# A change to a kernel

A Trainium2 kernel in raw Bass. Each change is traced through the code before it is run; then its result is given, and at the end why.

## The inputs

From the reference program:

~~~python
kernel_name = 'mk_adj_preln_d1_adj_r2_53883b'
_drawn_inputs = setup_inputs
def setup_inputs(seed: int=0):
    np.random.seed(seed)
    _w = jnp.asarray
    def _rec_inputs():
        import jax
        import jax.numpy as jnp
        _gk = jax.random.key(seed)
        x = 8.953e-05 + 1 * jax.random.normal(jax.random.fold_in(_gk, 1), (5000, 64), jnp.float32)
        _w = (1.0 + jnp.arange(5000, dtype=jnp.float32)) ** (-0.5)
        _w = _w / _w.mean()
        _pij = jnp.clip(0.0032 * _w[:, None] * _w[None, :], 0.0, 1.0)
        _a = jax.random.uniform(jax.random.fold_in(_gk, 2), (5000, 5000)) < _pij
        _a = jnp.logical_or(_a, jnp.eye(5000, dtype=bool))
        _af = _a.astype(jnp.float32)
        _af = _af * jax.random.uniform(jax.random.fold_in(_gk, 3), (5000, 5000), jnp.float32, 0.05, 1)
        adj = _af
        return (x, adj)
    x, adj = _rec_inputs()
    def _L0_gnn_setup():
        import jax, jax.numpy as jnp
        import numpy as np
        N = 5000
        F = 64
        H = 64
        EPS = 1e-07
        key = jax.random.key(seed)
        k1, k2, k3, k4, k5 = jax.random.split(key, 5)
        x = jax.random.normal(k1, (N, F), dtype=jnp.float32)
        adj_matrix = jax.random.uniform(k2, (N, N), dtype=jnp.float32)
        num_neighbors = jax.random.uniform(k3, (N,), dtype=jnp.float32)
        fc_w = jax.random.normal(k4, (H, 2 * F), dtype=jnp.float32) / np.sqrt(2 * F)
        fc_b = jax.random.normal(k5, (H,), dtype=jnp.float32) * 0.01
        return {'x': x, 'adj_matrix': adj_matrix, 'num_neighbors': num_neighbors, 'fc_w': fc_w, 'fc_b': fc_b}
    _L0_gnn_all = _L0_gnn_setup()
    _L0_gnn_in = {k: v for k, v in _L0_gnn_all.items() if k in ('num_neighbors', 'fc_w', 'fc_b')}
    del _L0_gnn_all
    return {'x': x, 'adj': adj, 'L0_gnn_num_neighbors': _L0_gnn_in['num_neighbors'], 'L0_gnn_fc_w': _L0_gnn_in['fc_w'], 'L0_gnn_fc_b': _L0_gnn_in['fc_b']}
def setup_inputs(seed=0):
    import zlib
    import numpy as np
    out = dict(_drawn_inputs(seed))
    spreads = {}
    factors = {}
    for name, (base, spread) in spreads.items():
        noise = np.random.default_rng([zlib.crc32(name.encode()), seed]).standard_normal(out[name].shape)
        drawn = base * np.exp(spread * noise) if base else spread * noise
        out[name] = jnp.asarray(drawn.astype(out[name].dtype))
    for name, factor in factors.items():
        out[name] = (out[name] * factor).astype(out[name].dtype)
    return out
~~~

## The kernel

This version passes the check below.

~~~python
from contextlib import ExitStack
import numpy as np
import concourse.bass as bass
from concourse import mybir
ALU = mybir.AluOpType
ACT = mybir.ActivationFunctionType
F32 = mybir.dt.float32
F32R = mybir.dt.float32r
AX_X = mybir.AxisListType.X
P = 128
BANK = 512
BANK_TILES = BANK // P
RAW = 6
SPLITS = RAW - 1
HALVES = 3
PEEL = (9, 15, 9)
ROUND = 8
LN_EPS = 1e-5
DIV_EPS = 1e-7
def gnn_layer(nc, x, adj_t, num_neighbors, fc_t, fc_b, out):
    N, F = x.shape
    CH = N // P
    REM = N - CH * P
    TILES = CH + 1
    assert 0 < REM <= 32 and TILES % ROUND == 0 and all((CH - k) % RAW == 0 for k in PEEL) and 2 * F == P
    GROUPS = [(0, 16, 0), (16, 16, 4), (32, 8, 2)]
    G = len(GROUPS)
    assert sum(g[1] for g in GROUPS) == TILES
    WIDE = GROUPS[0][1] * P
    ROUNDS = TILES // ROUND
    SUMS_AT = HALVES - 1
    TRANSPOSE_AT = {1 + 2 * r: r for r in range(ROUNDS)}
    HT_AT = {c + HALVES: r for c, r in TRANSPOSE_AT.items()}
    SELF_AT = {c + 2: r for c, r in TRANSPOSE_AT.items()}
    SELF_OUT_AT = {c + HALVES: r for c, r in SELF_AT.items()}
    NEIGHBOR_AT = [{}, {5: 0, 9: 1}, {2: 2, 3: 3}]
    FINISH_AT = [{c + HALVES: r for c, r in k.items()} for k in NEIGHBOR_AT]
    def cols(g):
        t0, tiles, _ = GROUPS[g]
        return t0 * P, min(N, (t0 + tiles) * P) - t0 * P
    def banks(g):
        w = cols(g)[1]
        return [(GROUPS[g][2] + b, b * BANK, min(BANK, w - b * BANK)) for b in range(-(-w // BANK))]
    def split_index(q, s):
        return q * SPLITS + s
    def half_slot(s):
        return s % HALVES
    def half_slot_free(n, s):
        last = [s - d for d in range(1, RAW + 1) if (s - d) % RAW != SPLITS and half_slot((s - d) % RAW) == half_slot(s)][0]
        return n + (last - s) + 1
    with ExitStack() as ctx:
        def sb(name, shape, dt=F32):
            return ctx.enter_context(nc.sbuf_tensor(name, shape, dt))
        def sem(name):
            return ctx.enter_context(nc.semaphore(name))
        raw = [sb(f"raw{s}", [P, WIDE]) for s in range(RAW)]
        hi = [sb(f"hi{s}", [P, WIDE], F32R) for s in range(HALVES)]
        lo = [sb(f"lo{s}", [P, WIDE], F32R) for s in range(HALVES)]
        adj_rem = sb("adj_rem", [REM, WIDE])
        x_sb = sb("x_sb", [P, TILES, F])
        h_sb = sb("h_sb", [P, TILES, F])
        square = sb("square", [P, TILES, F])
        self_sb = sb("self_sb", [P, TILES, F])
        h_parts = sb("h_parts", [P, TILES, 2, F], F32R)
        w_split = [sb(f"w_split{s}", [P, 2 * F], F32R) for s in range(SPLITS)]
        w_plain = sb("w_plain", [P, 2 * F])
        w_rem = sb("w_rem", [REM, 2 * F])
        ht = [sb(f"ht{i}", [F + 1, ROUND * P]) for i in range(2)]
        sums = sb("sums", [P, WIDE])
        prod = sb("prod", [P, ROUND * F])
        w_self = sb("w_self", [F + 1, F])
        w_nbr = sb("w_nbr", [2 * F, F])
        nn = sb("nn", [P, TILES])
        rnn = sb("rnn", [P, TILES])
        ident = sb("ident", [P, P])
        mean = sb("mean", [P, TILES])
        var = sb("var", [P, TILES])
        std = sb("std", [P, TILES])
        rstd = sb("rstd", [P, TILES])
        psum = [ctx.enter_context(nc.psum_tensor(f"bank{b}", [P, BANK], F32)) for b in range(8)]
        T_BANKS, S_BANK, Y_BANK = (2, 3), 0, [1, 1, 0, 1, 0]
        x_cleared = sem("x_cleared")
        x_loaded = [sem("x_loaded_first"), sem("x_loaded_rest")]
        nn_cleared = sem("nn_cleared")
        nn_loaded = sem("nn_loaded")
        weights_loaded = sem("weights_loaded")
        raw_loaded = [sem(f"raw_loaded{s}") for s in range(RAW)]
        rem_loaded = sem("rem_loaded")
        ln_dve = sem("ln_dve")
        ln_act = sem("ln_act")
        ident_cleared = sem("ident_cleared")
        ident_ready = sem("ident_ready")
        ones_ready = sem("ones_ready")
        h_hi_done = sem("h_hi_done")
        h_lo_done = sem("h_lo_done")
        plain_cleared = sem("plain_cleared")
        rem_ready = sem("rem_ready")
        staged = sem("staged")
        hi_done = sem("hi_done")
        lo_done = sem("lo_done")
        pe_done = sem("pe_done")
        rem_done = sem("rem_done")
        ht_transposed = sem("ht_transposed")
        ht_copied = sem("ht_copied")
        self_summed = sem("self_summed")
        self_copied = sem("self_copied")
        sums_copied = sem("sums_copied")
        y_ready = sem("y_ready")
        combine = sem("combine")
        out_ready = sem("out_ready")
        stored = sem("stored")
        rnn_chain = sem("rnn_chain")
        table_loaded = sem("table_loaded")
        LN_OPS = 8
        PARTS = [(0, ROUND), (ROUND, TILES)]
        x_main = x[0:CH * P, :].rearrange("(p t) f -> p t f", t=CH)
        nn_main = num_neighbors[0:CH * P].rearrange("(p t) -> p t", t=CH)
        nn_rem = num_neighbors[CH * P:N].rearrange("(p t) -> p t", t=1)
        out_main = out[0:CH * P, :].rearrange("(p t) f -> p t f", t=CH)
        bias_row = fc_b.rearrange("(a f) -> a f", a=1)
        def bcast(v):
            return v.unsqueeze(2).to_broadcast([P, v.shape[1], F])
        def steps(eng, g, step, between=None):
            for c in range(PEEL[g]):
                n = g * CH + c
                step(c, n, n // RAW, n % RAW)
                if between is not None:
                    between(c)
            with eng.Fori(0, (CH - PEEL[g]) // RAW) as it:
                for j in range(RAW):
                    c0 = PEEL[g] + j
                    n0 = g * CH + c0
                    step(it * RAW + c0, it * RAW + n0, it + n0 // RAW, n0 % RAW)
        def started(n, back):
            return not isinstance(n, int) or n >= back
        block = ctx.enter_context(nc.Block())
        @block.sync
        def _(sp):
            def load(g):
                c0, w = cols(g)
                def step(c, n, q, s):
                    if started(n, RAW):
                        if s < SPLITS:
                            sp.wait_ge(lo_done, split_index(q - 1, s) + 1)
                        else:
                            sp.wait_ge(pe_done, n - RAW + 1)
                    k0 = c * P
                    sp.dma_start(raw[s][:, 0:w], adj_t[bass.ds(k0, P), c0:c0 + w]).then_inc(raw_loaded[s], 16)
                return step
            def load_rem(g):
                c0, w = cols(g)
                if g:
                    sp.wait_ge(rem_done, g)
                sp.dma_start(adj_rem[:, 0:w], adj_t[CH * P:N, c0:c0 + w]).then_inc(rem_loaded, 16)
            def store(t0, t1):
                n_rows = min(t1, CH) - t0
                sp.dma_start(out_main[:, t0:t0 + n_rows, :], self_sb[:, t0:t0 + n_rows, :]).then_inc(stored, 16)
            sp.dma_start(x_sb[:, 0:ROUND, :], x_main[:, 0:ROUND, :]).then_inc(x_loaded[0], 16)
            sp.dma_start(x_sb[:, ROUND:CH, :], x_main[:, ROUND:CH, :]).then_inc(x_loaded[1], 16)
            sp.wait_ge(x_cleared, 1)
            sp.dma_start(x_sb[0:REM, CH, :], x[CH * P:N, :]).then_inc(x_loaded[1], 16)
            for g in range(G):
                steps(sp, g, load(g), lambda c, g=g: load_rem(g) if c == PEEL[g] - 1 else None)
                if g:
                    t0, tiles, _ = GROUPS[g - 1]
                    sp.wait_ge(out_ready, (t0 + tiles) // ROUND)
                    store(t0, t0 + tiles)
            t0, tiles, _ = GROUPS[G - 1]
            sp.wait_ge(out_ready, TILES // ROUND)
            store(t0, t0 + tiles)
            sp.dma_start(out[CH * P:N, :], self_sb[0:REM, CH, :]).then_inc(stored, 16)
            sp.wait_ge(stored, 16 * (G + 1))
        @block.gpsimd
        def _(pool):
            nc.gpsimd.memset(ident[:], 0.0).then_inc(ident_cleared, 1)
            pool.wait_ge(ident_cleared, 1)
            nc.gpsimd.affine_select(out=ident[:], in_=ident[:], compare_op=ALU.not_equal, fill=1.0, base=0,
                                    pattern=[[-1, P]], channel_multiplier=1).then_inc(ident_ready, 1)
            pool.wait_ge(plain_cleared, 2)
            pool.wait_ge(h_hi_done, 1)
            pool.wait_ge(h_lo_done, 1)
            def step(c, n, q, s):
                if started(n, RAW):
                    pool.wait_ge(pe_done, n - RAW + 1)
                if s < SPLITS:
                    nc.gpsimd.tensor_copy(w_split[s][:].rearrange("p (a b f) -> p a b f", a=1, b=2),
                                          h_parts[:, bass.ds(c, 1), :, :]).then_inc(staged, 1)
                else:
                    nc.gpsimd.tensor_copy(w_plain[:, 0:F].rearrange("p (a f) -> p a f", a=1),
                                          h_sb[:, bass.ds(c, 1), :]).then_inc(staged, 1)
            def rest_of_h(c):
                if c == ROUND - 1:
                    pool.wait_ge(h_hi_done, 2)
                    pool.wait_ge(h_lo_done, 2)
                    nc.gpsimd.tensor_copy(w_rem[:, 0:F], h_sb[0:REM, CH, :]).then_inc(rem_ready, 1)
            for g in range(G):
                steps(pool, g, step, rest_of_h if g == 0 else None)
        @block.scalar
        def _(act):
            act.wait_ge(nn_cleared, 1)
            nc.scalar.activation(std[:, 0:1], nn[:, 0:1], ACT.Sqrt).then_inc(table_loaded, 1)
            act.wait_ge(table_loaded, 1)
            act.dma_start(nn[:, 0:CH], nn_main).then_inc(nn_loaded, 16)
            act.dma_start(nn[0:REM, CH:TILES], nn_rem).then_inc(nn_loaded, 16)
            act.dma_start(w_self[0:F, :], fc_t[0:F, :]).then_inc(weights_loaded, 16)
            act.dma_start(w_self[F:F + 1, :], bias_row).then_inc(weights_loaded, 16)
            act.dma_start(w_nbr[0:F, :], fc_t[F:2 * F, :]).then_inc(weights_loaded, 16)
            act.dma_start(w_nbr[F:2 * F, :], fc_t[F:2 * F, :]).then_inc(weights_loaded, 16)
            def high(g):
                w = cols(g)[1]
                def step(c, n, q, s):
                    if s == SPLITS:
                        return
                    act.wait_ge(raw_loaded[s], 16 * q + 16)
                    free = half_slot_free(n, s)
                    if not isinstance(free, int) or free > 0:
                        act.wait_ge(pe_done, free)
                    nc.scalar.activation(hi[half_slot(s)][:, 0:w], raw[s][:, 0:w], ACT.Copy).then_inc(hi_done, 1)
                return step
            def ln_square(part):
                t0, t1 = PARTS[part]
                act.wait_ge(ln_dve, LN_OPS * part + 3)
                nc.scalar.activation(square[:, t0:t1, :], h_sb[:, t0:t1, :], ACT.Square).then_inc(ln_act, 1)
            def ln_std(part):
                t0, t1 = PARTS[part]
                act.wait_ge(ln_dve, LN_OPS * part + 5)
                nc.scalar.activation(std[:, t0:t1], var[:, t0:t1], ACT.Sqrt).then_inc(ln_act, 1)
            def split_h(part):
                t0, t1 = PARTS[part]
                act.wait_ge(ln_dve, LN_OPS * (part + 1))
                nc.scalar.activation(h_parts[:, t0:t1, 0, :], h_sb[:, t0:t1, :], ACT.Copy).then_inc(h_hi_done, 1)
            def copy_ht(r):
                for i, b in enumerate(T_BANKS):
                    act.wait_ge(ht_transposed, 2 * r + i + 1)
                    if r >= 2 and i == 0:
                        act.wait_ge(self_summed, r - 1)
                    nc.scalar.activation(ht[r % 2][0:F, i * BANK:(i + 1) * BANK], psum[b][0:F, :],
                                         ACT.Copy).then_inc(ht_copied, 1)
            def copy_sums(g):
                act.wait_ge(rem_done, g + 1)
                if g:
                    act.wait_ge(y_ready, (GROUPS[g - 1][0] + GROUPS[g - 1][1]) // ROUND)
                for b, c0, w in banks(g):
                    nc.scalar.activation(sums[:, c0:c0 + w], psum[b][:, 0:w], ACT.Copy).then_inc(sums_copied, 1)
            ln_square(0)
            ln_std(0)
            split_h(0)
            for g in range(G):
                def between(c, g=g):
                    if g == 0 and 1 <= c <= 3:
                        (ln_square, ln_std, split_h)[c - 1](1)
                    if g and c == SUMS_AT:
                        copy_sums(g - 1)
                    if g == 1 and c in HT_AT:
                        copy_ht(HT_AT[c])
                steps(act, g, high(g), between)
            copy_sums(G - 1)
        @block.vector
        def _(dve):
            nc.vector.memset(x_sb[:, CH, :], 0.0).then_inc(x_cleared, 1)
            nc.vector.memset(nn[:], 1.0).then_inc(nn_cleared, 1)
            for i in range(2):
                nc.vector.memset(ht[i][F:F + 1, :], 1.0).then_inc(ones_ready, 1)
            nc.vector.memset(w_plain[:], 0.0).then_inc(plain_cleared, 1)
            nc.vector.memset(w_rem[:], 0.0).then_inc(plain_cleared, 1)
            def low(g):
                w = cols(g)[1]
                def step(c, n, q, s):
                    if s == SPLITS:
                        return
                    dve.wait_ge(hi_done, split_index(q, s) + 1)
                    i = half_slot(s)
                    nc.vector.tensor_tensor(lo[i][:, 0:w], raw[s][:, 0:w], hi[i][:, 0:w].bitcast(F32),
                                            ALU.subtract).then_inc(lo_done, 1)
                return step
            def invert_neighbors():
                dve.wait_ge(nn_loaded, 32)
                nc.vector.tensor_scalar(nn[:], nn[:], DIV_EPS, None, ALU.add).then_inc(rnn_chain, 1)
                dve.wait_ge(rnn_chain, 1)
                nc.vector.reciprocal(rnn[:], nn[:]).then_inc(rnn_chain, 1)
            def center(part):
                t0, t1 = PARTS[part]
                if part:
                    dve.wait_ge(x_loaded[1], 32)
                else:
                    dve.wait_ge(x_loaded[0], 16)
                nc.vector.tensor_reduce(mean[:, t0:t1], x_sb[:, t0:t1, :], AX_X, ALU.add).then_inc(ln_dve, 1)
                dve.wait_ge(ln_dve, LN_OPS * part + 1)
                nc.vector.tensor_scalar(mean[:, t0:t1], mean[:, t0:t1], 1.0 / F, None, ALU.mult).then_inc(ln_dve, 1)
                dve.wait_ge(ln_dve, LN_OPS * part + 2)
                nc.vector.tensor_tensor(h_sb[:, t0:t1, :], x_sb[:, t0:t1, :], bcast(mean[:, t0:t1]),
                                        ALU.subtract).then_inc(ln_dve, 1)
            def variance(part):
                t0, t1 = PARTS[part]
                dve.wait_ge(ln_act, 2 * part + 1)
                nc.vector.tensor_reduce(var[:, t0:t1], square[:, t0:t1, :], AX_X, ALU.add).then_inc(ln_dve, 1)
                dve.wait_ge(ln_dve, LN_OPS * part + 4)
                nc.vector.tensor_scalar(var[:, t0:t1], var[:, t0:t1], 1.0 / F, LN_EPS, ALU.mult,
                                        ALU.add).then_inc(ln_dve, 1)
            def normalize(part):
                t0, t1 = PARTS[part]
                dve.wait_ge(ln_act, 2 * part + 2)
                nc.vector.reciprocal(rstd[:, t0:t1], std[:, t0:t1]).then_inc(ln_dve, 1)
                dve.wait_ge(ln_dve, LN_OPS * part + 6)
                nc.vector.tensor_tensor(h_sb[:, t0:t1, :], h_sb[:, t0:t1, :], bcast(rstd[:, t0:t1]),
                                        ALU.mult).then_inc(ln_dve, 1)
                dve.wait_ge(ln_dve, LN_OPS * part + 7)
                nc.vector.tensor_scalar(h_sb[:, t0:t1, :], h_sb[:, t0:t1, :], 0.0, None, ALU.max).then_inc(ln_dve, 1)
            def low_h(part):
                t0, t1 = PARTS[part]
                dve.wait_ge(h_hi_done, part + 1)
                nc.vector.tensor_tensor(h_parts[:, t0:t1, 1, :], h_sb[:, t0:t1, :],
                                        h_parts[:, t0:t1, 0, :].bitcast(F32), ALU.subtract).then_inc(h_lo_done, 1)
            def copy_self(r):
                dve.wait_ge(self_summed, r + 1)
                nc.vector.tensor_copy(self_sb[:, r * ROUND:(r + 1) * ROUND, :],
                                      psum[S_BANK][:].rearrange("p (t f) -> p t f", f=F)).then_inc(self_copied, 1)
            def finish(r):
                t = slice(r * ROUND, (r + 1) * ROUND)
                p3 = prod[:].rearrange("p (t f) -> p t f", f=F)
                dve.wait_ge(y_ready, r + 1)
                if r == 0:
                    dve.wait_ge(rnn_chain, 2)
                nc.vector.tensor_tensor(p3, psum[Y_BANK[r]][:].rearrange("p (t f) -> p t f", f=F),
                                        bcast(rnn[:, t]), ALU.mult).then_inc(combine, 1)
                dve.wait_ge(combine, 2 * r + 1)
                dve.wait_ge(self_copied, r + 1)
                nc.vector.tensor_tensor(self_sb[:, t, :], p3, self_sb[:, t, :], ALU.add).then_inc(combine, 1)
                dve.wait_ge(combine, 2 * r + 2)
                nc.vector.scalar_tensor_tensor(self_sb[:, t, :], self_sb[:, t, :], 0.0, x_sb[:, t, :],
                                               ALU.max, ALU.add).then_inc(out_ready, 1)
            center(0)
            variance(0)
            normalize(0)
            low_h(0)
            for g in range(G):
                def between(c, g=g):
                    if g == 0 and c <= 3:
                        (center, variance, normalize, low_h)[c](1)
                    if g == 0 and c == PEEL[g] - 1:
                        invert_neighbors()
                    if g == 1 and c in SELF_OUT_AT:
                        copy_self(SELF_OUT_AT[c])
                    if c in FINISH_AT[g]:
                        finish(FINISH_AT[g][c])
                steps(dve, g, low(g), between)
            finish(GROUPS[G - 1][0] // ROUND)
        @block.tensor
        def _(pe):
            def transpose_h(r):
                if r:
                    pe.wait_ge(ht_copied, 2 * r)
                else:
                    pe.wait_ge(sums_copied, len(banks(0)))
                for i in range(ROUND):
                    t = r * ROUND + i
                    b = T_BANKS[i // BANK_TILES]
                    last = nc.tensor.transpose(psum[b][0:F, (i % BANK_TILES) * P:(i % BANK_TILES + 1) * P],
                                               h_sb[:, t, :], ident[:])
                    if i % BANK_TILES == BANK_TILES - 1:
                        last.then_inc(ht_transposed, 1)
            def self_part(r):
                pe.wait_ge(ht_copied, 2 * (r + 1))
                if r:
                    pe.wait_ge(self_copied, r)
                for i in range(ROUND):
                    last = nc.tensor.matmul(psum[S_BANK][:, i * F:(i + 1) * F],
                                            ht[r % 2][:, i * P:(i + 1) * P], w_self[:], start=True, stop=True)
                last.then_inc(self_summed, 1)
            def neighbor_part(r, g):
                i0 = r * ROUND - GROUPS[g][0]
                before = sum(len(banks(k)) for k in range(g))
                pe.wait_ge(sums_copied, before + min(len(banks(g)), -(-(i0 + ROUND) // BANK_TILES)))
                users = [k for k in range(r) if Y_BANK[k] == Y_BANK[r]]
                if users:
                    pe.wait_ge(combine, 2 * users[-1] + 1)
                for i in range(ROUND):
                    last = nc.tensor.matmul(psum[Y_BANK[r]][:, i * F:(i + 1) * F],
                                            sums[:, (i0 + i) * P:(i0 + i + 1) * P], w_nbr[:], start=True, stop=True)
                last.then_inc(y_ready, 1)
            def remainder(g):
                pe.wait_ge(rem_loaded, 16 * (g + 1))
                for b, c0, w in banks(g):
                    last = nc.tensor.matmul(psum[b][:, 0:w], w_rem[:], adj_rem[:, c0:c0 + w], start=False, stop=True)
                last.then_inc(rem_done, 1)
            def multiply(g):
                def step(c, n, q, s):
                    first = isinstance(c, int) and c == 0
                    pe.wait_ge(staged, n + 1)
                    if s < SPLITS:
                        i = half_slot(s)
                        pe.wait_ge(hi_done, split_index(q, s) + 1)
                        for b, c0, w in banks(g):
                            nc.tensor.matmul(psum[b][:, 0:w], w_split[s][:], hi[i][:, c0:c0 + w],
                                             start=first, stop=False)
                        pe.wait_ge(lo_done, split_index(q, s) + 1)
                        for b, c0, w in banks(g):
                            last = nc.tensor.matmul(psum[b][:, 0:w], w_split[s][:], lo[i][:, c0:c0 + w],
                                                    start=False, stop=False)
                    else:
                        pe.wait_ge(raw_loaded[s], 16 * q + 16)
                        for b, c0, w in banks(g):
                            last = nc.tensor.matmul(psum[b][:, 0:w], w_plain[:], raw[s][:, c0:c0 + w],
                                                    start=first, stop=False)
                    last.then_inc(pe_done, 1)
                return step
            for g in range(G):
                if g == 2:
                    pe.wait_ge(ht_copied, 2 * (TILES // ROUND))
                def between(c, g=g):
                    if g == 1 and c in SELF_AT:
                        self_part(SELF_AT[c])
                    if g == 1 and c in TRANSPOSE_AT:
                        transpose_h(TRANSPOSE_AT[c])
                    if c in NEIGHBOR_AT[g]:
                        neighbor_part(NEIGHBOR_AT[g][c], g - 1)
                steps(pe, g, multiply(g), between)
                if g == 0:
                    pe.wait_ge(rem_ready, 1)
                    pe.wait_ge(ident_ready, 1)
                    pe.wait_ge(ones_ready, 2)
                    pe.wait_ge(weights_loaded, 64)
                remainder(g)
            neighbor_part(GROUPS[G - 1][0] // ROUND, G - 1)
def kernel(x, adj, L0_gnn_num_neighbors, L0_gnn_fc_w, L0_gnn_fc_b):
    import concourse.bacc as _bacc
    from concourse.bass_utils import run_bass_kernel_spmd as _run
    x = np.ascontiguousarray(x)
    n, f = x.shape
    whole = n // P * P
    order = np.concatenate([np.arange(whole).reshape(P, whole // P).T.ravel(), np.arange(whole, n)])
    arrays = {
        "x": x,
        "adj_t": np.ascontiguousarray(np.asarray(adj)[order][:, order].T),
        "num_neighbors": np.ascontiguousarray(L0_gnn_num_neighbors),
        "fc_t": np.ascontiguousarray(np.asarray(L0_gnn_fc_w).T),
        "fc_b": np.ascontiguousarray(L0_gnn_fc_b),
    }
    nc = _bacc.Bacc("TRN2", target_bir_lowering=False, num_devices=1)
    args = [nc.dram_tensor(k, v.shape, mybir.dt.from_np(v.dtype), kind="ExternalInput").ap() for k, v in arrays.items()]
    out = nc.dram_tensor("out", (n, f), F32, kind="ExternalOutput").ap()
    gnn_layer(nc, *args, out)
    r = _run(nc, [arrays], core_ids=[0])
    return r.results[0]["out"]
~~~

## The check

Each version is built for the chip and then run in the instruction-level simulator with its race detector on. The run must end, and the outputs must be finite and agree with the reference within bounds. A version can fail by a data race, a semaphore race, a deadlock, NaN or inf, wrong values, a read of memory that it has not written, or a refusal by the build. The simulator fills memory that was never written with NaN and refuses most reads of bytes that still belong to an earlier tile.

## Change 1, to the kernel above

~~~diff
--- before.py
+++ after.py
@@ -11,9 +11,12 @@
 BANK = 512
 BANK_TILES = BANK // P
 RAW = 6
+PLAIN = 2
 SPLITS = RAW - 1
+EXTRA = PLAIN
 HALVES = 3
-PEEL = (9, 15, 9)
+PEEL = (8, 14, 8)
+LAST = 1
 ROUND = 8
 LN_EPS = 1e-5
 DIV_EPS = 1e-7
@@ -22,18 +25,19 @@
     CH = N // P
     REM = N - CH * P
     TILES = CH + 1
-    assert 0 < REM <= 32 and TILES % ROUND == 0 and all((CH - k) % RAW == 0 for k in PEEL) and 2 * F == P
+    assert 0 < REM <= 32 and TILES % ROUND == 0 and all((CH - k - LAST) % RAW == 0 for k in PEEL) and 2 * F == P
     GROUPS = [(0, 16, 0), (16, 16, 4), (32, 8, 2)]
     G = len(GROUPS)
     assert sum(g[1] for g in GROUPS) == TILES
     WIDE = GROUPS[0][1] * P
     ROUNDS = TILES // ROUND
+    REM_AT = 7
     SUMS_AT = HALVES - 1
     TRANSPOSE_AT = {1 + 2 * r: r for r in range(ROUNDS)}
     HT_AT = {c + HALVES: r for c, r in TRANSPOSE_AT.items()}
     SELF_AT = {c + 2: r for c, r in TRANSPOSE_AT.items()}
-    SELF_OUT_AT = {c + HALVES: r for c, r in SELF_AT.items()}
-    NEIGHBOR_AT = [{}, {5: 0, 9: 1}, {2: 2, 3: 3}]
+    SELF_OUT_AT = {c + 2: r for c, r in SELF_AT.items()}
+    NEIGHBOR_AT = [{}, {5: 0, 9: 1}, {2: 2, 5: 3}]
     FINISH_AT = [{c + HALVES: r for c, r in k.items()} for k in NEIGHBOR_AT]
     def cols(g):
         t0, tiles, _ = GROUPS[g]
@@ -41,12 +45,14 @@
     def banks(g):
         w = cols(g)[1]
         return [(GROUPS[g][2] + b, b * BANK, min(BANK, w - b * BANK)) for b in range(-(-w // BANK))]
+    def plain(n, s):
+        return s == PLAIN or (isinstance(n, int) and n < EXTRA)
     def split_index(q, s):
-        return q * SPLITS + s
+        return q * SPLITS + s - (s > PLAIN) - EXTRA
     def half_slot(s):
-        return s % HALVES
+        return (s - (s > PLAIN)) % HALVES
     def half_slot_free(n, s):
-        last = [s - d for d in range(1, RAW + 1) if (s - d) % RAW != SPLITS and half_slot((s - d) % RAW) == half_slot(s)][0]
+        last = [s - d for d in range(1, RAW + 1) if (s - d) % RAW != PLAIN and half_slot((s - d) % RAW) == half_slot(s)][0]
         return n + (last - s) + 1
     with ExitStack() as ctx:
         def sb(name, shape, dt=F32):
@@ -62,8 +68,8 @@
         square = sb("square", [P, TILES, F])
         self_sb = sb("self_sb", [P, TILES, F])
         h_parts = sb("h_parts", [P, TILES, 2, F], F32R)
-        w_split = [sb(f"w_split{s}", [P, 2 * F], F32R) for s in range(SPLITS)]
-        w_plain = sb("w_plain", [P, 2 * F])
+        w_split = [sb(f"w_split{s}", [P, 2 * F], F32R) for s in range(RAW)]
+        w_plain = [sb(f"w_plain{s}", [P, 2 * F]) for s in range(PLAIN + 1)]
         w_rem = sb("w_rem", [REM, 2 * F])
         ht = [sb(f"ht{i}", [F + 1, ROUND * P]) for i in range(2)]
         sums = sb("sums", [P, WIDE])
@@ -121,16 +127,20 @@
         def bcast(v):
             return v.unsqueeze(2).to_broadcast([P, v.shape[1], F])
         def steps(eng, g, step, between=None):
-            for c in range(PEEL[g]):
+            def written_out(c):
                 n = g * CH + c
                 step(c, n, n // RAW, n % RAW)
+            for c in range(PEEL[g]):
+                written_out(c)
                 if between is not None:
                     between(c)
-            with eng.Fori(0, (CH - PEEL[g]) // RAW) as it:
+            with eng.Fori(0, (CH - PEEL[g] - LAST) // RAW) as it:
                 for j in range(RAW):
                     c0 = PEEL[g] + j
                     n0 = g * CH + c0
                     step(it * RAW + c0, it * RAW + n0, it + n0 // RAW, n0 % RAW)
+            for c in range(CH - LAST, CH):
+                written_out(c)
         def started(n, back):
             return not isinstance(n, int) or n >= back
         block = ctx.enter_context(nc.Block())
@@ -140,7 +150,7 @@
                 c0, w = cols(g)
                 def step(c, n, q, s):
                     if started(n, RAW):
-                        if s < SPLITS:
+                        if not plain(n - RAW, s):
                             sp.wait_ge(lo_done, split_index(q - 1, s) + 1)
                         else:
                             sp.wait_ge(pe_done, n - RAW + 1)
@@ -159,8 +169,23 @@
             sp.dma_start(x_sb[:, ROUND:CH, :], x_main[:, ROUND:CH, :]).then_inc(x_loaded[1], 16)
             sp.wait_ge(x_cleared, 1)
             sp.dma_start(x_sb[0:REM, CH, :], x[CH * P:N, :]).then_inc(x_loaded[1], 16)
+            def between(g):
+                def other(c):
+                    if c == REM_AT - 2:
+                        load_rem(g)
+                    if g == 0 and c == RAW - 1:
+                        load_small()
+                return other
+            def load_small():
+                sp.wait_ge(table_loaded, 1)
+                sp.dma_start(nn[:, 0:CH], nn_main).then_inc(nn_loaded, 16)
+                sp.dma_start(nn[0:REM, CH:TILES], nn_rem).then_inc(nn_loaded, 16)
+                sp.dma_start(w_self[0:F, :], fc_t[0:F, :]).then_inc(weights_loaded, 16)
+                sp.dma_start(w_self[F:F + 1, :], bias_row).then_inc(weights_loaded, 16)
+                sp.dma_start(w_nbr[0:F, :], fc_t[F:2 * F, :]).then_inc(weights_loaded, 16)
+                sp.dma_start(w_nbr[F:2 * F, :], fc_t[F:2 * F, :]).then_inc(weights_loaded, 16)
             for g in range(G):
-                steps(sp, g, load(g), lambda c, g=g: load_rem(g) if c == PEEL[g] - 1 else None)
+                steps(sp, g, load(g), between(g))
                 if g:
                     t0, tiles, _ = GROUPS[g - 1]
                     sp.wait_ge(out_ready, (t0 + tiles) // ROUND)
@@ -176,17 +201,17 @@
             pool.wait_ge(ident_cleared, 1)
             nc.gpsimd.affine_select(out=ident[:], in_=ident[:], compare_op=ALU.not_equal, fill=1.0, base=0,
                                     pattern=[[-1, P]], channel_multiplier=1).then_inc(ident_ready, 1)
-            pool.wait_ge(plain_cleared, 2)
+            pool.wait_ge(plain_cleared, PLAIN + 2)
             pool.wait_ge(h_hi_done, 1)
             pool.wait_ge(h_lo_done, 1)
             def step(c, n, q, s):
                 if started(n, RAW):
                     pool.wait_ge(pe_done, n - RAW + 1)
-                if s < SPLITS:
+                if not plain(n, s):
                     nc.gpsimd.tensor_copy(w_split[s][:].rearrange("p (a b f) -> p a b f", a=1, b=2),
                                           h_parts[:, bass.ds(c, 1), :, :]).then_inc(staged, 1)
                 else:
-                    nc.gpsimd.tensor_copy(w_plain[:, 0:F].rearrange("p (a f) -> p a f", a=1),
+                    nc.gpsimd.tensor_copy(w_plain[s][:, 0:F].rearrange("p (a f) -> p a f", a=1),
                                           h_sb[:, bass.ds(c, 1), :]).then_inc(staged, 1)
             def rest_of_h(c):
                 if c == ROUND - 1:
@@ -199,17 +224,10 @@
         def _(act):
             act.wait_ge(nn_cleared, 1)
             nc.scalar.activation(std[:, 0:1], nn[:, 0:1], ACT.Sqrt).then_inc(table_loaded, 1)
-            act.wait_ge(table_loaded, 1)
-            act.dma_start(nn[:, 0:CH], nn_main).then_inc(nn_loaded, 16)
-            act.dma_start(nn[0:REM, CH:TILES], nn_rem).then_inc(nn_loaded, 16)
-            act.dma_start(w_self[0:F, :], fc_t[0:F, :]).then_inc(weights_loaded, 16)
-            act.dma_start(w_self[F:F + 1, :], bias_row).then_inc(weights_loaded, 16)
-            act.dma_start(w_nbr[0:F, :], fc_t[F:2 * F, :]).then_inc(weights_loaded, 16)
-            act.dma_start(w_nbr[F:2 * F, :], fc_t[F:2 * F, :]).then_inc(weights_loaded, 16)
             def high(g):
                 w = cols(g)[1]
                 def step(c, n, q, s):
-                    if s == SPLITS:
+                    if plain(n, s):
                         return
                     act.wait_ge(raw_loaded[s], 16 * q + 16)
                     free = half_slot_free(n, s)
@@ -237,7 +255,7 @@
                     nc.scalar.activation(ht[r % 2][0:F, i * BANK:(i + 1) * BANK], psum[b][0:F, :],
                                          ACT.Copy).then_inc(ht_copied, 1)
             def copy_sums(g):
-                act.wait_ge(rem_done, g + 1)
+                act.wait_ge(pe_done, CH * (g + 1))
                 if g:
                     act.wait_ge(y_ready, (GROUPS[g - 1][0] + GROUPS[g - 1][1]) // ROUND)
                 for b, c0, w in banks(g):
@@ -245,10 +263,11 @@
             ln_square(0)
             ln_std(0)
             split_h(0)
+            ln_square(1)
             for g in range(G):
                 def between(c, g=g):
-                    if g == 0 and 1 <= c <= 3:
-                        (ln_square, ln_std, split_h)[c - 1](1)
+                    if g == 0 and c in (3, 4):
+                        (ln_std, split_h)[c - 3](1)
                     if g and c == SUMS_AT:
                         copy_sums(g - 1)
                     if g == 1 and c in HT_AT:
@@ -261,12 +280,12 @@
             nc.vector.memset(nn[:], 1.0).then_inc(nn_cleared, 1)
             for i in range(2):
                 nc.vector.memset(ht[i][F:F + 1, :], 1.0).then_inc(ones_ready, 1)
-            nc.vector.memset(w_plain[:], 0.0).then_inc(plain_cleared, 1)
-            nc.vector.memset(w_rem[:], 0.0).then_inc(plain_cleared, 1)
+            for w in (*w_plain, w_rem):
+                nc.vector.memset(w[:], 0.0).then_inc(plain_cleared, 1)
             def low(g):
                 w = cols(g)[1]
                 def step(c, n, q, s):
-                    if s == SPLITS:
+                    if plain(n, s):
                         return
                     dve.wait_ge(hi_done, split_index(q, s) + 1)
                     i = half_slot(s)
@@ -333,10 +352,12 @@
             variance(0)
             normalize(0)
             low_h(0)
+            center(1)
+            variance(1)
             for g in range(G):
                 def between(c, g=g):
-                    if g == 0 and c <= 3:
-                        (center, variance, normalize, low_h)[c](1)
+                    if g == 0 and c in (3, 4):
+                        (normalize, low_h)[c - 3](1)
                     if g == 0 and c == PEEL[g] - 1:
                         invert_neighbors()
                     if g == 1 and c in SELF_OUT_AT:
@@ -379,15 +400,17 @@
                                             sums[:, (i0 + i) * P:(i0 + i + 1) * P], w_nbr[:], start=True, stop=True)
                 last.then_inc(y_ready, 1)
             def remainder(g):
+                pe.wait_ge(rem_ready, 1)
                 pe.wait_ge(rem_loaded, 16 * (g + 1))
                 for b, c0, w in banks(g):
-                    last = nc.tensor.matmul(psum[b][:, 0:w], w_rem[:], adj_rem[:, c0:c0 + w], start=False, stop=True)
+                    last = nc.tensor.matmul(psum[b][:, 0:w], w_rem[:], adj_rem[:, c0:c0 + w], start=False, stop=False)
                 last.then_inc(rem_done, 1)
             def multiply(g):
                 def step(c, n, q, s):
                     first = isinstance(c, int) and c == 0
+                    end = isinstance(c, int) and c == CH - 1
                     pe.wait_ge(staged, n + 1)
-                    if s < SPLITS:
+                    if not plain(n, s):
                         i = half_slot(s)
                         pe.wait_ge(hi_done, split_index(q, s) + 1)
                         for b, c0, w in banks(g):
@@ -396,18 +419,20 @@
                         pe.wait_ge(lo_done, split_index(q, s) + 1)
                         for b, c0, w in banks(g):
                             last = nc.tensor.matmul(psum[b][:, 0:w], w_split[s][:], lo[i][:, c0:c0 + w],
-                                                    start=False, stop=False)
+                                                    start=False, stop=end)
                     else:
                         pe.wait_ge(raw_loaded[s], 16 * q + 16)
                         for b, c0, w in banks(g):
-                            last = nc.tensor.matmul(psum[b][:, 0:w], w_plain[:], raw[s][:, c0:c0 + w],
-                                                    start=first, stop=False)
+                            last = nc.tensor.matmul(psum[b][:, 0:w], w_plain[s][:], raw[s][:, c0:c0 + w],
+                                                    start=first, stop=end)
                     last.then_inc(pe_done, 1)
                 return step
             for g in range(G):
                 if g == 2:
                     pe.wait_ge(ht_copied, 2 * (TILES // ROUND))
                 def between(c, g=g):
+                    if c == REM_AT:
+                        remainder(g)
                     if g == 1 and c in SELF_AT:
                         self_part(SELF_AT[c])
                     if g == 1 and c in TRANSPOSE_AT:
@@ -416,11 +441,9 @@
                         neighbor_part(NEIGHBOR_AT[g][c], g - 1)
                 steps(pe, g, multiply(g), between)
                 if g == 0:
-                    pe.wait_ge(rem_ready, 1)
                     pe.wait_ge(ident_ready, 1)
                     pe.wait_ge(ones_ready, 2)
                     pe.wait_ge(weights_loaded, 64)
-                remainder(g)
             neighbor_part(GROUPS[G - 1][0] // ROUND, G - 1)
 def kernel(x, adj, L0_gnn_num_neighbors, L0_gnn_fc_w, L0_gnn_fc_b):
     import concourse.bacc as _bacc
~~~

### Trace

1. The hunks in order.
 - Constants: `PLAIN = 2`, `EXTRA = 2`, `PEEL = (8, 14, 8)`, `LAST = 1`.
 - Schedule: `REM_AT = 7`, `SELF_OUT_AT` at c+2, and `NEIGHBOR_AT` group 2 becomes `{2: 2, 5: 3}`.
 - Slot maths: `plain`, `split_index`, `half_slot`, `half_slot_free`, over `raw`, `hi`, `lo`.
 - Buffers: six `w_split`, three `w_plain`.
 - `steps`: a written-out last chunk with no `between`.
 - Sync: the wait choice in `load`, `load_rem` at c=5, and `load_small` taking six DMAs from scalar (`nn_loaded`, `weights_loaded`).
 - Pool: `plain_cleared` wait, `w_plain[s]`.
 - Scalar: DMAs removed, `copy_sums` waits `pe_done`, part-1 layer norm moved.
 - Vector: memsets, `center(1)` and `variance(1)` moved ahead.
 - Tensor: `remainder` at c=7, `stop=end`.

2. Shapes: N=5000, CH=39, REM=8, TILES=40. The assert needs (39-8-1)=30 and (39-14-1)=24 to be multiples of 6, and both are. Group 0 covers n=0..38 (peeled 0..7, loop 8..37, last 38). Group 1 covers 39..77 (peeled 39..52, loop 53..76, last 77). Group 2 covers 78..116 (peeled 78..85, loop 86..115, last 116).

3. Does `split_index` match the increments? Plain chunks are n=0, 1, 2 and then every s=2. The first split, n=3, gives 0+3-1-2=0. Then n=4 gives 1, n=5 gives 2, n=6 gives 5-2=3, n=7 gives 4, and n=9 gives 5+3-1-2=5. The numbering is dense, so every `hi_done` and `lo_done` wait names its own increment.

4. Are the half slots safe? Slots for s=0,1,3,4,5 are 0,1,2,0,1. `half_slot_free` gives n-1 for s=0 (previous user n-2), n-1 for s=1 (n-2), n-5 for s=3 (n-6), and n-3 for s=4 and s=5 (n-4). Each is the previous user's `pe_done` count. n=3 gives -2 and skips the wait. n=4 waits for 1 and n=5 for 2, which plain chunks 0 and 1 supply without a `hi` copy from scalar.

5. Is `raw` reloaded too early? n=6 has `plain(0, 0)` true, so sync waits `pe_done` 1; n=7 waits 2; n=8 waits 3. n=9 waits `lo_done` ≥ 1, and that subtract itself followed the ScalarE copy through `hi_done`. In the loops the symbolic n leaves only s==2 plain, and n-6 is at least 2 there, so the choice agrees. The last chunks have s=2, 5, 2 and integer n; they agree too.

6. `w_plain`: three memsets plus `w_rem` make 4, equal to `PLAIN + 2`. Columns F..2F stay zero and columns 0..F are written by the pool before `staged`. `w_split[2]` is never read. SBUF use is about 189 KiB per partition, against the usable 208 KiB or so, which leaves ample room.

7. Part-1 layer norm. Vector runs `center(1)` (`x_loaded[1]` ≥ 32, both loads issued by sync before its adj loop), reaching `ln_dve` 11. Scalar's `ln_square(1)` waits 11 and makes `ln_act` 3. `variance(1)` waits 3 and reaches 13. After chunk 3, `ln_std(1)` waits 13 and makes 4, and `normalize(1)` takes `ln_dve` to 16. After chunk 4 come `split_h(1)` and `low_h(1)`. Pool needs both at c=7, and chunks 0..7 use only part 0. No cycle.

8. `load_small`: could the `nn` DMA race the memset or the table-warming read? `sp.wait_ge(table_loaded, 1)` follows an activation that waited `nn_cleared`. `invert_neighbors` at c=7 waits 32. Closed.

9. Remainder at c=7, group 0: `rem_ready` comes from pool after its chunk 7, and `rem_loaded` from sync at c=5. For group 1 sync waits `rem_done` 1, already given. `copy_sums` now waits `pe_done` 39; the Trainium skill's tensor engine page says MATMULs start and complete in program order, so the remainder matmuls have landed by then. `stop` moves to chunk 38, 77 or 116.

10. Group 1 interleave: transposes at c=1,3,5,7,9, `HT_AT` 4,6,8,10,12, `SELF_AT` 3,5,7,9,11, `SELF_OUT_AT` 5,7,9,11,13, neighbors 5 and 9, finishes 8 and 12. All keys are below 14. Scalar's c=4 (n=43) waits `pe_done` 42, that is c=2, which needs `sums_copied` 4 from scalar's c=2: met. PE `self_part(1)` at c=5 needs `ht_copied` 4 (scalar c=6, whose free value is 40) and `self_copied` 1 (vector c=5, after PE c=3). PE c=7 needs `self_copied` 2 from vector c=7 and `ht_copied` 6 from scalar c=8, whose free value 44 is PE c=4. These progress.

11. Group 2 interleave. `NEIGHBOR_AT[2]` is `{2: 2, 5: 3}`, and `FINISH_AT = [{c + HALVES: r ...}]` with HALVES=3 gives `{5: 2, 8: 3}`. Is c=8 ever passed to `between`? `steps` calls it only inside `for c in range(PEEL[g])`, and `PEEL[2]` is 8, so c runs 0..7. The Fori body calls only `step`, and `for c in range(CH - LAST, CH): written_out(c)` calls no `between`. Thus `finish(3)` is never emitted. In the old code the key was 6 with a peel of 9.

12. Consequence. On PE, `neighbor_part(2)` at c=2 and `neighbor_part(3)` at c=5 are both emitted; the latter waits `combine` 3, given by `finish(1)`. `neighbor_part(4)` waits `combine` 5, given by `finish(2)`. So `y_ready` reaches 5. Vector emits finishes 0, 1, 2, leaving `combine` at 6 and `out_ready` at 3. Then `finish(4)` does its multiply, bringing `combine` to 7, and meets `dve.wait_ge(combine, 2 * r + 1)`, which is 9. Only vector's `finish` increments `combine`, so vector stops there for ever.

13. Sync agrees: after group 2's loads, `sp.wait_ge(out_ready, (t0 + tiles) // ROUND)` with t0=16, tiles=16 needs 4, while `out_ready` stays at 3. It stalls as well.

14. Anything earlier? `copy_sums(1)` waits `pe_done` 78 and `y_ready` 2, both available. Bank 0 for `neighbor_part(2)` was drained by `copy_self(4)` in vector's c=13 of group 1, and PE has since waited on later `lo_done` values. Group 2's banks 2 and 3 wait `ht_copied` 10. No race or illegal operand appears before the stall.

15. Weighing: the lost `finish(3)` is fixed by Python-time indices and holds on every schedule. No competing earlier fault was found in the slot, layer norm or remainder changes. The forecast is a hang near the end, with vector waiting for `combine` 9 at value 7 and sync waiting for `out_ready` 4 at value 3.

Verdict before the run: it deadlocks (chance of passing: 2 in 100).

### Result

The version deadlocked.

~~~text
DeadlockException: Deadlock detected!
simulate(): machine quiescent with 5 timeline(s) still parked — deadlock:
  Core 0: DVE waits for an instruction of its own.
  The program has branches, so an instruction said to be still to come may never run.
  Core 0: DVE is stuck at I-1233 (EventSemaphore, just before kernel.py:347): combine (Sem133) is 7 and must be >= 9. DVE I-1234 (TensorTensor, kernel.py:347) would add 1, but comes 1 instruction after this wait, on the same engine.
  Core 0: PL is stuck at I-1990 (EventSemaphore, just after kernel.py:214): barrier_Pool_Activation_PE_DVE_SP_gather (Sem96) is 2 and must be >= 4. SP I-1987 (Drain, just after kernel.py:196) would add 1, but comes 4 instructions after I-414, where SP is stuck; 1 more instruction would add to it.
  Core 0: PE is stuck at I-1984 (EventSemaphore, just after kernel.py:399): barrier_Pool_Activation_PE_DVE_SP_release (Sem97) is 0 and must be >= 1. PL I-1991 (EventSemaphore) would add 4, but comes 1 instruction after I-1990, where PL is stuck.
  Core 0: ACT is stuck at I-1982 (EventSemaphore, just after kernel.py:262): barrier_Pool_Activation_PE_DVE_SP_release (Sem97) is 0 and must be >= 1. PL I-1991 (EventSemaphore) would add 4, but comes 1 instruction after I-1990, where PL is stuck.
  Core 0: SP is stuck at I-414 (DMACopy, kernel.py:167): out_ready (Sem134) is 3 and must be >= 4. DVE I-1236 (TensorScalarPtr, kernel.py:349) would add 1, but comes 2 instructions after I-1233, where DVE is stuck.
~~~

## Trying a fix

Steps 11 to 13 found it: `finish(3)` is never emitted, hence DVE at `combine` 7 of 9 and SP at `out_ready` 3 of 4; the other three only await the end barrier. Its key must fall below `PEEL[2]`, so `neighbor_part(3)` belongs at chunk 4 or earlier.

~~~diff
--- before.py
+++ after.py
@@ -38,5 +38,5 @@
     SELF_AT = {c + 2: r for c, r in TRANSPOSE_AT.items()}
     SELF_OUT_AT = {c + 2: r for c, r in SELF_AT.items()}
-    NEIGHBOR_AT = [{}, {5: 0, 9: 1}, {2: 2, 5: 3}]
+    NEIGHBOR_AT = [{}, {5: 0, 9: 1}, {2: 2, 4: 3}]
     FINISH_AT = [{c + HALVES: r for c, r in k.items()} for k in NEIGHBOR_AT]
     def cols(g):
~~~

`FINISH_AT[2]` becomes `{5: 2, 7: 3}`, both below 8, so `combine` can reach 10 and `out_ready` 5. At chunk 4 `neighbor_part(3)` needs `sums_copied` 8, from scalar's chunk 2, and `combine` 3, from `finish(1)` in group 1. No cycle appears. The new risk is what the stall hid: the last combines, the three last stores and the values. The stores and their total of 64 agree with the code, so a pass is likely. Chance of passing: 93 in 100.

The patched version passed the check.

The run confirms that the moved key ends the deadlock, with finite outputs within bounds in the simulator; the patched version was not run on a chip. The patch cures the fault. It gives up one chunk of the distance that the change put between `neighbor_part(2)` and `neighbor_part(3)`. A `FINISH_AT` offset of 2 for this entry would also give key 7, but no run tried it.

## Why change 1 failed

The deciding rule comes from the code: a call looked up in `between` is emitted only if its key is a chunk of the peel, because neither the Fori body nor the written-out last chunk calls `between`. Before the change, key 3 + 3 = 6 lay below a peel of 9. A chip would hang too: the waits need increments that no instruction left to run can make, which the Trainium skill's page on debugging hangs lists as an unsatisfiable set of semaphore waits.

The trace in hindsight. Step 11 decided it by comparing key 8 with a peel of 8, and steps 12 and 13 carried it to the two stalled waits with the values that the message prints. The doubts of steps 3 to 10 on slots, layer norm order, remainder and interleave concern lines that the patched version also has, and its pass supports them in the simulator only. Step 9's reliance on matmul completion order rests on the Trainium skill, not on the run. The trace named no second fault, and the run showed none.

To carry over. When a change shortens a peeled loop or moves keys of a table looked up only in that loop, compare every derived key, offset included, with the last index visited. A key past the end silently drops its call and the semaphore increments in it.
